# A change to a kernel

A Trainium2 kernel in Tile for eight cores. Each change is traced through the code before it is run; then its result is given, and at the end why.

## The kernel

This version passes the check below. Lines that stand in the diff are not repeated here, as marked.

~~~python
import concourse.bass as bass
import concourse.tile as tile
from concourse import mybir
F32 = mybir.dt.float32
BF16 = mybir.dt.bfloat16
AF = mybir.ActivationFunctionType
OP = mybir.AluOpType
AX = mybir.AxisListType
PSUM = bass.MemoryType.PSUM
P = 128
D = 256
H = 16
HD = 16
E = 8
F = 512
C = 128
EPS = 1e-5
def input_shard_spec():
    ax = ("core_a", "core_b", "hbm")
    return {"x": (ax, None, None), "ctx_1024": (ax, None, None)}
def kernel(tc, ins, outs):
    nc = tc.nc
# ... lines 23 to 28 stand in the diff
        act = st.enter_context(tc.tile_pool(name="act", bufs=1))
# ... lines 30 to 59 stand in the diff
            u_ = ctile(wpool, [P, 2, F], BF16, f"wu{e}")
            d_ = ctile(wpool, [P, 4, D], BF16, f"wd{e}")
            nc.sync.dma_start(out=g_[:], in_=ins["L0_ffn_kernel_gating_EDF"][e].rearrange("(k p) f -> p k f", p=P))
            nc.sync.dma_start(out=u_[:], in_=ins["L0_ffn_kernel_up_EDF"][e].rearrange("(k p) f -> p k f", p=P))
            nc.sync.dma_start(out=d_[:], in_=ins["L0_ffn_kernel_down_EFD"][e].rearrange("(k p) d -> p k d", p=P))
# ... lines 65 to 267 stand in the diff
                    for j in range(2):
# ... lines 269 to 312 stand in the diff
            cc.remote_dma_broadcast_einops(every[:], mine[:].rearrange("p b j d -> p (b j d)"), remote_sem=recv,
                                           repeat="R p f -> S p R f")
            cc.wait_inc(recv, 16, acquire=[every[:]])
        ov = out.rearrange("(r b) (p j) d -> b p r (j d)", b=2, j=2)
        for b in range(2):
            nc.sync.dma_start(out=ov[b], in_=every[:].rearrange("p r (b f) -> b p r f", b=2)[b])
~~~

## The check

Each version is built for the chip and then run in the instruction-level simulator with its race detector on. The run must end, and the outputs must be finite and agree with the reference within bounds. A version can fail by a data race, a semaphore race, a deadlock, NaN or inf, wrong values, a read of memory that it has not written, or a refusal by the build. The simulator fills memory that was never written with NaN and refuses most reads of bytes that still belong to an earlier tile. Tile gives a tile its slot at its first write; tiles of one tag take their slots in the order in which the code first writes them, while other ready work may be reordered; a deadlock over slots is found when the kernel is built.

## Change 1, to the kernel above

~~~diff
--- before.py
+++ after.py
@@ -23,6 +23,10 @@
     x, ctx = ins["x"], ins["ctx_1024"]
     out = outs[0]
     from contextlib import ExitStack
+    I32 = mybir.dt.int32
+    U32 = mybir.dt.uint32
+    F16 = mybir.dt.float16
+    ET = mybir.EngineType
     with ExitStack() as st:
         const = st.enter_context(tc.tile_pool(name="const", bufs=1))
         wpool = st.enter_context(tc.tile_pool(name="wpool", bufs=1))
@@ -30,30 +34,44 @@
         work = st.enter_context(tc.tile_pool(name="work", bufs=2))
         ps_s = st.enter_context(tc.tile_pool(name="ps_s", bufs=2, space=PSUM))
         ps_o = st.enter_context(tc.tile_pool(name="ps_o", bufs=1, space=PSUM))
-        ps_m = st.enter_context(tc.tile_pool(name="ps_m", bufs=1, space=PSUM))
+        ps_m = st.enter_context(tc.tile_pool(name="ps_m", bufs=2, space=PSUM))
         def ctile(pool, shape, dt, name):
             return pool.tile(shape, dt, name=name, tag=name)
+        def wtile(shape, dt, name, bufs=2):
+            return work.tile(shape, dt, name=name, tag=name, bufs=bufs)
+        def psum_m(shape, dt):
+            return ps_m.tile(shape, dt, name="pm", tag="m")
+        def psum_s(shape, dt=F32):
+            return ps_s.tile(shape, dt, name="sc", tag="sc")
+        def psum_o(shape=(P, 2, 512)):
+            return ps_o.tile(list(shape), F32, name="po", tag="po")
         xt = ctile(act, [P, 2, 2, D], BF16, "xt")
         ct = ctile(act, [P, 2, 2, D], BF16, "ct")
-        for b in range(2):
+        brow = ctile(const, [2, H, 32], BF16, "brow")
+        gt = ctile(const, [P, 2], BF16, "gt")
+        bvb = ctile(const, [P, D], BF16, "bvb")
+        wr = ctile(const, [P, 2, E], BF16, "wr")
+        w_in = {n: ctile(wpool, [P, 2, D], BF16, "raw" + n) for n in ("Wk", "Wq", "Wv")}
+        nc.vector.memset(brow[:], 0.0)
+        def ldw(n):
+            nc.scalar.dma_start(out=w_in[n][:], in_=ins["L0_xattn_" + n].rearrange("(k p) d -> p k d", p=P))
+        def ldx(b):
             nc.sync.dma_start(out=xt[:, b], in_=x[b].rearrange("(p j) d -> p j d", j=2))
+        def ldc(b):
             nc.sync.dma_start(out=ct[:, b], in_=ctx[b].rearrange("(p j) d -> p j d", j=2))
-        w_in = {}
-        for n in ("Wk", "Wq", "Wv"):
-            t = ctile(wpool, [P, 2, D], BF16, "raw" + n)
-            nc.scalar.dma_start(out=t[:], in_=ins["L0_xattn_" + n].rearrange("(k p) d -> p k d", p=P))
-            w_in[n] = t
-        brow = ctile(const, [2, H, 32], BF16, "brow")
-        nc.vector.memset(brow[:], 0.0)
-        nc.gpsimd.dma_start(out=brow[0:1, :, 0:HD], in_=ins["L0_xattn_bq"].rearrange("(o h i) -> o h i", o=1, h=H))
-        nc.gpsimd.dma_start(out=brow[1:2, :, 0:HD], in_=ins["L0_xattn_bk"].rearrange("(o h i) -> o h i", o=1, h=H))
-        bvb = ctile(const, [P, D], BF16, "bvb")
-        nc.gpsimd.dma_start(out=bvb[:], in_=ins["L0_xattn_bv"][:].partition_broadcast(P))
-        gt = ctile(const, [P, 2], BF16, "gt")
-        nc.gpsimd.dma_start(out=gt[:, 0:1], in_=ins["g_xattn"][:].partition_broadcast(P))
-        nc.gpsimd.dma_start(out=gt[:, 1:2], in_=ins["g_ffn"][:].partition_broadcast(P))
-        wr = ctile(const, [P, 2, E], BF16, "wr")
-        nc.gpsimd.dma_start(out=wr[:], in_=ins["L0_ffn_router_kernel_DE"].rearrange("(k p) e -> p k e", p=P))
+        ldx(0)
+        ldw("Wk")
+        ldc(0)
+        ldw("Wq")
+        nc.sync.dma_start(out=brow[0:1, :, 0:HD], in_=ins["L0_xattn_bq"].rearrange("(o h i) -> o h i", o=1, h=H))
+        nc.sync.dma_start(out=brow[1:2, :, 0:HD], in_=ins["L0_xattn_bk"].rearrange("(o h i) -> o h i", o=1, h=H))
+        ldw("Wv")
+        nc.sync.dma_start(out=gt[:, 0:1], in_=ins["g_xattn"][:].partition_broadcast(P))
+        ldx(1)
+        ldc(1)
+        nc.sync.dma_start(out=bvb[:], in_=ins["L0_xattn_bv"][:].partition_broadcast(P))
+        nc.sync.dma_start(out=gt[:, 1:2], in_=ins["g_ffn"][:].partition_broadcast(P))
+        nc.sync.dma_start(out=wr[:], in_=ins["L0_ffn_router_kernel_DE"].rearrange("(k p) e -> p k e", p=P))
         wg, wu, wd = [], [], []
         for e in range(E):
             g_ = ctile(wpool, [P, 2, F], BF16, f"wg{e}")
@@ -65,203 +83,248 @@
             wg.append(g_)
             wu.append(u_)
             wd.append(d_)
+        wqp = ctile(wpool, [P, 2, H, 32], BF16, "wqp")
+        wkp = ctile(wpool, [P, 2, H, 32], BF16, "wkp")
+        wvT = ctile(wpool, [P, 2, D], BF16, "wvT")
+        nc.vector.memset(wkp[:], 0.0)
+        nc.vector.memset(wqp[:], 0.0)
+        dume = ctile(const, [P, 1], F32, "dume")
+        nc.vector.memset(dume[:], 0.0)
+        nc.scalar.activation(dume[:], dume[:], AF.Exp)
         ident = ctile(const, [P, P], BF16, "ident")
         nc.gpsimd.memset(ident[:], 0.0)
         nc.gpsimd.affine_select(out=ident[:], in_=ident[:], compare_op=OP.not_equal, fill=1.0, base=0,
                                 pattern=[[-1, P]], channel_multiplier=1)
-        triu = ctile(const, [P, P], BF16, "triu")
-        nc.gpsimd.memset(triu[:], 1.0)
-        nc.gpsimd.affine_select(out=triu[:], in_=triu[:], compare_op=OP.is_gt, fill=0.0, base=0,
-                                pattern=[[1, P]], channel_multiplier=-1)
-        ones = ctile(const, [P, P], BF16, "ones")
-        nc.vector.memset(ones[:], 1.0)
-        iotac = ctile(const, [P, C], BF16, "iotac")
-        nc.gpsimd.iota(iotac[:], pattern=[[1, C]], base=0, channel_multiplier=0,
-                       allow_small_or_imprecise_dtypes=True)
         mhalf = ctile(const, [P, 2], F32, "mhalf")
         nc.gpsimd.memset(mhalf[:], -0.5)
+        va = ctile(act, [P, 2, 2, H, HD + 1], BF16, "va")
+        nc.gpsimd.memset(va[:, :, :, :, HD:HD + 1], 1.0)
         tg = ctile(const, [P, 2], F32, "tg")
-        nc.scalar.activation(tg[:], gt[:], AF.Tanh)
-        def layernorm(src_tiles, n, tagp):
-            mv = work.tile([P, n, 2], F32, name="mv", tag="mv" + tagp)
-            for i, s in enumerate(src_tiles):
-                bs = work.tile([P, 6], F32, name="bs", tag="bs")
-                nc.vector.bn_stats(out=bs[:], in_=s)
-                nc.vector.bn_aggr(out=mv[:, i, :], in_=bs[:])
-            ve = work.tile([P, n], F32, name="ve", tag="ve" + tagp)
+        def layernorm(srcs, tagp):
+            n = len(srcs)
+            mv = wtile([P, n, 2], F32, "mv" + tagp)
+            bs = wtile([P, n, 6], F32, "bs" + tagp)
+            for i, s in enumerate(srcs):
+                nc.vector.bn_stats(out=bs[:, i], in_=s)
+                nc.vector.bn_aggr(out=mv[:, i, :], in_=bs[:, i])
+            ve = wtile([P, n], F32, "ve" + tagp)
             nc.vector.tensor_scalar(out=ve[:], in0=mv[:, :, 1], scalar1=EPS, scalar2=None, op0=OP.add)
-            rs = work.tile([P, n], F32, name="rs", tag="rs" + tagp)
+            rs = wtile([P, n], F32, "rs" + tagp)
             nc.gpsimd.tensor_tensor(out=rs[:], in0=ve[:], in1=mhalf[:, 0:n], op=OP.pow)
             return mv, rs
-        def psum_m(shape, dt, tag="m", bufs=2):
-            return ps_m.tile(shape, dt, name="pm", tag=tag, bufs=bufs)
-        wqp = ctile(wpool, [P, 2, H, 32], BF16, "wqp")
-        wkp = ctile(wpool, [P, 2, H, 32], BF16, "wkp")
-        wvT = ctile(wpool, [P, 2, D], BF16, "wvT")
-        nc.gpsimd.memset(wqp[:], 0.0)
-        nc.gpsimd.memset(wkp[:], 0.0)
-        for n, dst in (("Wk", wkp), ("Wq", wqp), ("Wv", wvT)):
+        bqk = ctile(const, [P, 4, 2], F32, "bqk")
+        cT = ctile(act, [P, 2, 4, P], BF16, "cT")
+        xnT = ctile(act, [P, 2, 4, P], BF16, "xnT")
+        qT = ctile(act, [P, 2, 4, 2 * P], BF16, "qT")
+        kT = ctile(act, [P, 2, 4, 2 * P], BF16, "kT")
+        def w_transposes(n, dst, ev):
             pt = psum_m([P, 2, D], BF16)
             for dk in range(2):
                 for ek in range(2):
                     nc.tensor.transpose(out=pt[:, dk, ek * P:(ek + 1) * P],
                                         in_=w_in[n][:, ek, dk * P:(dk + 1) * P], identity=ident[:])
             if n == "Wv":
-                nc.vector.tensor_copy(out=dst[:], in_=pt[:])
+                ev(out=dst[:], in_=pt[:])
             else:
-                nc.vector.tensor_copy(out=dst[:, :, :, 0:HD], in_=pt[:].rearrange("p k (h i) -> p k h i", h=H))
+                ev(out=dst[:, :, :, 0:HD], in_=pt[:].rearrange("p k (h i) -> p k h i", h=H))
+        def xpose(src, b, dst, ev):
+            pt = psum_m([P, 2, 2, P], BF16)
+            for j in range(2):
+                for dk in range(2):
+                    nc.tensor.transpose(out=pt[:, dk, j], in_=src[:, j, dk * P:(dk + 1) * P], identity=ident[:])
+            ev(out=dst[:, :, 2 * b:2 * b + 2], in_=pt[:])
+        def proj(b, dst, wp, src, bi, alloc, ng, engs):
+            for g0 in range(0, 4, ng):
+                pp = alloc([P, ng, 2 * P], F32)
+                for gg in range(ng):
+                    g = g0 + gg
+                    for dk in range(2):
+                        nc.tensor.matmul(pp[:, gg], lhsT=wp[:, dk, 4 * g:4 * g + 4].rearrange("p h i -> p (h i)"),
+                                         rhs=src[:, dk, 2 * b:2 * b + 2].rearrange("p j t -> p (j t)"),
+                                         start=(dk == 0), stop=(dk == 1))
+                for gg in range(ng):
+                    g = g0 + gg
+                    if engs[g] == "v":
+                        nc.vector.tensor_scalar(out=dst[:, b, g], in0=pp[:, gg], scalar1=bqk[:, g, bi:bi + 1],
+                                                scalar2=None, op0=OP.add)
+                    else:
+                        nc.scalar.activation(dst[:, b, g], pp[:, gg], AF.Identity, bias=bqk[:, g, bi:bi + 1])
+        def ln1(b):
+            mv, rs = layernorm([xt[:, b, j] for j in range(2)], "1")
+            xn = wtile([P, 2, D], BF16, "xn")
+            for j in range(2):
+                nc.vector.tensor_scalar(out=xn[:, j], in0=xt[:, b, j], scalar1=mv[:, j, 0:1],
+                                        scalar2=rs[:, j:j + 1], op0=OP.subtract, op1=OP.mult)
+            return xn
+        def vproj(b):
+            pv = psum_m([P, 2, D], F32)
+            for j in range(2):
+                for dk in range(2):
+                    nc.tensor.matmul(pv[:, j], lhsT=cT[:, dk, 2 * b + j], rhs=wvT[:, dk],
+                                     start=(dk == 0), stop=(dk == 1))
+            nc.vector.tensor_scalar(out=va[:, b, :, :, 0:HD], in0=pv[:].rearrange("p j (h i) -> p j h i", h=H),
+                                    scalar1=tg[:, 0:1], scalar2=None, op0=OP.mult)
+        vcopy = nc.vector.tensor_copy
+        def acopy(out, in_):
+            nc.scalar.copy(out=out, in_=in_)
+        xn0 = ln1(0)
+        w_transposes("Wk", wkp, acopy)
+        xpose(ct[:, 0], 0, cT, acopy)
+        w_transposes("Wq", wqp, vcopy)
         pb = psum_m([P, 4, 2], BF16)
         for g in range(4):
             nc.tensor.transpose(out=pb[:, g, :], in_=brow[:, 4 * g:4 * g + 4, :].rearrange("o h i -> o (h i)"),
                                 identity=ident[0:2, 0:2])
-        bqk = ctile(const, [P, 4, 2], F32, "bqk")
-        nc.vector.tensor_copy(out=bqk[:], in_=pb[:])
-        xnT = ctile(act, [P, 2, 4, P], BF16, "xnT")
-        cT = ctile(act, [P, 2, 4, P], BF16, "cT")
-        qT = ctile(act, [P, 2, 4, 2 * P], BF16, "qT")
-        kT = ctile(act, [P, 2, 4, 2 * P], BF16, "kT")
-        va = ctile(act, [P, 2, 2, H, HD + 1], BF16, "va")
-        nc.gpsimd.memset(va[:, :, :, :, HD:HD + 1], 1.0)
-        for b in range(2):
-            mv, rs = layernorm([xt[:, b, j] for j in range(2)], 2, "1")
-            xn = work.tile([P, 2, D], BF16, name="xn", tag="xn")
-            for j in range(2):
-                nc.vector.tensor_scalar(out=xn[:, j], in0=xt[:, b, j], scalar1=mv[:, j, 0:1],
-                                        scalar2=rs[:, j:j + 1], op0=OP.subtract, op1=OP.mult)
-            pt = psum_m([P, 2, 2, P], BF16)
-            for j in range(2):
-                for dk in range(2):
-                    nc.tensor.transpose(out=pt[:, dk, j], in_=ct[:, b, j, dk * P:(dk + 1) * P], identity=ident[:])
-            nc.vector.tensor_copy(out=cT[:, :, 2 * b:2 * b + 2], in_=pt[:])
-            pt = psum_m([P, 2, 2, P], BF16)
-            for j in range(2):
-                for dk in range(2):
-                    nc.tensor.transpose(out=pt[:, dk, j], in_=xn[:, j, dk * P:(dk + 1) * P], identity=ident[:])
-            nc.scalar.copy(out=xnT[:, :, 2 * b:2 * b + 2], in_=pt[:])
-            for (dst, wp, src, bi) in ((kT, wkp, cT, 1), (qT, wqp, xnT, 0)):
-                for g2 in range(2):
-                    pp = psum_m([P, 2, 2 * P], F32)
-                    for gg in range(2):
-                        g = g2 * 2 + gg
-                        for dk in range(2):
-                            nc.tensor.matmul(pp[:, gg], lhsT=wp[:, dk, 4 * g:4 * g + 4].rearrange("p h i -> p (h i)"),
-                                             rhs=src[:, dk, 2 * b:2 * b + 2].rearrange("p j t -> p (j t)"),
-                                             start=(dk == 0), stop=(dk == 1))
-                    for gg in range(2):
-                        g = g2 * 2 + gg
-                        if bi == 1:
-                            nc.vector.tensor_scalar(out=dst[:, b, g], in0=pp[:, gg], scalar1=bqk[:, g, bi:bi + 1],
-                                                    scalar2=None, op0=OP.add)
-                        else:
-                            nc.scalar.activation(dst[:, b, g], pp[:, gg], AF.Identity, bias=bqk[:, g, bi:bi + 1])
-            pv = psum_m([P, 2, D], F32)
-            for j in range(2):
-                for dk in range(2):
-                    nc.tensor.matmul(pv[:, j], lhsT=cT[:, dk, 2 * b + j], rhs=wvT[:, dk],
-                                     start=(dk == 0), stop=(dk == 1))
-            nc.vector.tensor_copy(out=va[:, b, :, :, 0:HD], in_=pv[:].rearrange("p j (h i) -> p j h i", h=H))
-        tbv = ctile(const, [P, D], F32, "tbv")
-        nc.vector.tensor_scalar(out=tbv[:], in0=bvb[:], scalar1=tg[:, 0:1], scalar2=None, op0=OP.mult)
-        xb = ctile(act, [P, 2, 2, D], F32, "xb")
-        for b in range(2):
-            for j in range(2):
-                nc.gpsimd.tensor_tensor(out=xb[:, b, j], in0=xt[:, b, j], in1=tbv[:], op=OP.add)
+        vcopy(out=bqk[:], in_=pb[:])
+        xpose(xn0, 0, xnT, vcopy)
+        proj(0, kT, wkp, cT, 1, psum_s, 4, "svvv")
+        proj(0, qT, wqp, xnT, 0, psum_s, 4, "vsss")
+        w_transposes("Wv", wvT, vcopy)
+        nc.scalar.activation(tg[:, 0:1], gt[:, 0:1], AF.Tanh)
+        vproj(0)
         x1 = ctile(act, [P, 2, 2, D], F32, "x1")
         mine = ctile(act, [P, 2, 2, D], BF16, "mine")
+        xb = ctile(act, [P, 2, 2, D], F32, "xb")
         def attention(b):
-            po = [ps_o.tile([P, H, HD + 1], F32, name=f"po{j}", tag=f"po{j}") for j in range(2)]
+            po = psum_o()
+            pov = po[:, :, 0:H * (HD + 1)].rearrange("p j (h i) -> p j h i", h=H)
             for hp in range(8):
                 g, hh = divmod(hp * 2, 4)
-                sc = ps_s.tile([P, 2, 2, 2 * P], F32, name="sc", tag="sc")
+                sc = psum_s([P, 2, 2, 2 * P])
                 for kt in range(2):
                     for i in range(2):
                         r = 32 * (hh + i)
                         nc.tensor.matmul(sc[:, i, kt], lhsT=kT[r:r + 32, b, g, kt * P:(kt + 1) * P],
                                          rhs=qT[r:r + 32, b, g, :], start=True, stop=True)
-                pr = work.tile([P, 2, 2, 2 * P], BF16, name="pr", tag="pr", bufs=3)
+                pr = wtile([P, 2, 2, 2 * P], BF16, "pr", 3)
                 nc.scalar.activation(pr[:], sc[:], AF.Exp, scale=0.25)
                 for i in range(2):
                     h = hp * 2 + i
                     for j in range(2):
                         for kt in range(2):
-                            nc.tensor.matmul(po[j][:, h], lhsT=pr[:, i, kt, j * P:(j + 1) * P], rhs=va[:, b, kt, h],
+                            nc.tensor.matmul(pov[:, j, h], lhsT=pr[:, i, kt, j * P:(j + 1) * P], rhs=va[:, b, kt, h],
                                              start=(kt == 0), stop=(kt == 1))
-            for j in range(2):
-                rl = work.tile([P, H], F32, name="rl", tag="rl")
-                nc.vector.reciprocal(out=rl[:], in_=po[j][:, :, HD])
-                nc.vector.tensor_scalar(out=rl[:], in0=rl[:], scalar1=tg[:, 0:1], scalar2=None, op0=OP.mult)
-                at = work.tile([P, H, HD], F32, name="at", tag="at")
-                nc.vector.tensor_tensor(out=at[:], in0=po[j][:, :, 0:HD],
-                                        in1=rl[:].unsqueeze(2).to_broadcast([P, H, HD]), op=OP.mult)
-                nc.vector.tensor_tensor(out=x1[:, b, j], in0=at[:].rearrange("p h i -> p (h i)"), in1=xb[:, b, j],
-                                        op=OP.add)
-        def moe(b):
-            mv, rs = layernorm([x1[:, b, j] for j in range(2)], 2, "2")
-            hi = work.tile([P, 2, D], BF16, name="hi", tag="hi")
-            lo = work.tile([P, 2, D], BF16, name="lo", tag="lo")
-            xf = work.tile([P, 2, D], F32, name="xf", tag="xf")
-            for j in range(2):
-                nc.vector.tensor_scalar(out=xf[:, j], in0=x1[:, b, j], scalar1=mv[:, j, 0:1],
+            rl = wtile([P, 2, H], F32, "rl")
+            nc.vector.reciprocal(out=rl[:], in_=pov[:, :, :, HD])
+            at = wtile([P, 2, H, HD], F32, "at")
+            nc.vector.tensor_tensor(out=at[:], in0=pov[:, :, :, 0:HD],
+                                    in1=rl[:].unsqueeze(3).to_broadcast([P, 2, H, HD]), op=OP.mult)
+            nc.vector.tensor_tensor(out=x1[:, b], in0=at[:].rearrange("p j h i -> p j (h i)"), in1=xb[:, b],
+                                    op=OP.add)
+        tbv = ctile(const, [P, D], F32, "tbv")
+        nc.gpsimd.tensor_scalar(out=tbv[:], in0=bvb[:], scalar1=tg[:, 0:1], scalar2=None, op0=OP.mult)
+        for b in range(2):
+            for j in range(2):
+                nc.gpsimd.tensor_tensor(out=xb[:, b, j], in0=xt[:, b, j], in1=tbv[:], op=OP.add)
+        attention(0)
+        xn1 = ln1(1)
+        xpose(ct[:, 1], 1, cT, vcopy)
+        xpose(xn1, 1, xnT, vcopy)
+        proj(1, kT, wkp, cT, 1, psum_m, 2, "vvvv")
+        proj(1, qT, wqp, xnT, 0, psum_m, 2, "vvvv")
+        vproj(1)
+        identf = ctile(const, [P, P], F32, "identf")
+        nc.gpsimd.tensor_copy(out=identf[:], in_=ident[:])
+        onesf = ctile(const, [P, P], F32, "onesf")
+        nc.gpsimd.memset(onesf[:], 1.0 / D)
+        tri = ctile(const, [P, P], BF16, "tri")
+        nc.gpsimd.memset(tri[:], 1.0)
+        nc.gpsimd.affine_select(out=tri[:], in_=tri[:], compare_op=OP.is_gt, fill=0.0, base=0,
+                                pattern=[[1, P]], channel_multiplier=-1)
+        nc.gpsimd.affine_select(out=tri[:], in_=tri[:], compare_op=OP.not_equal, fill=512.0, base=0,
+                                pattern=[[-1, P]], channel_multiplier=1)
+        ones = ctile(const, [P, P], BF16, "ones")
+        nc.gpsimd.memset(ones[:], 1.0)
+        iotac = ctile(const, [P, C], F16, "iotac")
+        nc.gpsimd.iota(iotac[:], pattern=[[1, C]], base=512, channel_multiplier=0,
+                       allow_small_or_imprecise_dtypes=True)
+        iota8 = ctile(const, [P, E], F32, "iota8")
+        nc.gpsimd.iota(iota8[:], pattern=[[1, E]], base=0, channel_multiplier=0,
+                       allow_small_or_imprecise_dtypes=True)
+        wrc = ctile(const, [P, 2, E], F32, "wrc")
+        wrf = ctile(const, [P, 2, E], F32, "wrf")
+        nc.gpsimd.tensor_copy(out=wrf[:], in_=wr[:])
+        pwm = psum_m([P, E], F32)
+        for dk in range(2):
+            nc.tensor.matmul(pwm[:], lhsT=onesf[:], rhs=wrf[:, dk], start=(dk == 0), stop=(dk == 1))
+        nc.vector.tensor_tensor(out=wrc[:], in0=wrf[:], in1=pwm[:].unsqueeze(1).to_broadcast([P, 2, E]),
+                                op=OP.subtract)
+        attention(1)
+        nc.scalar.activation(tg[:, 1:2], gt[:, 1:2], AF.Tanh)
+        def route(b):
+            R = {}
+            ptf = psum_m([P, 2, 2, P], F32)
+            for j in range(2):
+                for dk in range(2):
+                    nc.tensor.transpose(out=ptf[:, dk, j], in_=x1[:, b, j, dk * P:(dk + 1) * P], identity=identf[:])
+            x1T = wtile([P, 2, 2, P], F32, "x1T")
+            vcopy(out=x1T[:], in_=ptf[:])
+            pl = psum_m([P, 2, E], F32)
+            for j in range(2):
+                for dk in range(2):
+                    nc.tensor.matmul(pl[:, j], lhsT=x1T[:, dk, j], rhs=wrc[:, dk], start=(dk == 0), stop=(dk == 1))
+            mv, rs = layernorm([x1[:, b, j] for j in range(2)], "2")
+            lg = wtile([P, 2, E], F32, "lg")
+            vcopy(out=lg[:], in_=pl[:])
+            mx = wtile([P, 2, 8], F32, "mx")
+            ix = wtile([P, 2, 8], U32, "ix")
+            for j in range(2):
+                nc.vector.max(out=mx[:, j], in_=lg[:, j])
+                nc.vector.max_index(out=ix[:, j], in_max=mx[:, j], in_values=lg[:, j])
+            ixf = wtile([P, 2, 2], F32, "ixf")
+            vcopy(out=ixf[:], in_=ix[:, :, 0:2])
+            E12 = wtile([P, 2, 2, E], F32, "E12")
+            nc.vector.tensor_tensor(out=E12[:].rearrange("p j k e -> p (j k) e"),
+                                    in0=iota8[:].unsqueeze(1).to_broadcast([P, 4, E]),
+                                    in1=ixf[:].rearrange("p j k -> p (j k)").unsqueeze(2).to_broadcast([P, 4, E]),
+                                    op=OP.is_equal)
+            m2 = wtile([P, 2, E], BF16, "m2")
+            nc.vector.tensor_tensor(out=m2[:], in0=E12[:, :, 0], in1=E12[:, :, 1], op=OP.add)
+            pp = psum_m([P, 3, E], F32)
+            nc.tensor.matmul(pp[:, 0], lhsT=tri[:], rhs=m2[:, 0], start=True, stop=True)
+            nc.tensor.matmul(pp[:, 1], lhsT=ones[:], rhs=m2[:, 0], start=True, stop=False)
+            nc.tensor.matmul(pp[:, 1], lhsT=tri[:], rhs=m2[:, 1], start=False, stop=True)
+            for j in range(2):
+                nc.tensor.matmul(pp[:, 2], lhsT=ones[:], rhs=m2[:, j], start=(j == 0), stop=(j == 1))
+            pos = wtile([P, 3, E], F32, "pos")
+            vcopy(out=pos[:], in_=pp[:])
+            S = wtile([P, 2, E, C], BF16, "S")
+            for e in range(E):
+                for j in range(2):
+                    nc.vector.tensor_scalar(out=S[:, j, e], in0=iotac[:], scalar1=pos[:, j, e:e + 1], scalar2=None,
+                                            op0=OP.is_equal)
+            hi = wtile([P, 2, D], BF16, "hi")
+            for j in range(2):
+                nc.vector.tensor_scalar(out=hi[:, j], in0=x1[:, b, j], scalar1=mv[:, j, 0:1],
                                         scalar2=rs[:, j:j + 1], op0=OP.subtract, op1=OP.mult)
-            nc.vector.tensor_copy(out=hi[:], in_=xf[:])
-            nc.vector.tensor_tensor(out=lo[:], in0=xf[:], in1=hi[:], op=OP.subtract)
-            hlT = work.tile([P, 2, 2, 2, P], BF16, name="hlT", tag="hlT")
-            for s, src in enumerate((hi, lo)):
-                pt = psum_m([P, 2, 2, P], BF16)
-                for j in range(2):
-                    for dk in range(2):
-                        nc.tensor.transpose(out=pt[:, dk, j], in_=src[:, j, dk * P:(dk + 1) * P], identity=ident[:])
-                nc.vector.tensor_copy(out=hlT[:, s], in_=pt[:])
-            pl = psum_m([P, 2, E], F32)
-            for j in range(2):
-                for i, (s, dk) in enumerate(((0, 0), (0, 1), (1, 0), (1, 1))):
-                    nc.tensor.matmul(pl[:, j], lhsT=hlT[:, s, dk, j], rhs=wr[:, dk], start=(i == 0), stop=(i == 3))
-            lg = work.tile([P, 2, E], F32, name="lg", tag="lg")
-            nc.vector.tensor_copy(out=lg[:], in_=pl[:])
-            mx = work.tile([P, 2, 8], F32, name="mx", tag="mx")
-            for j in range(2):
-                nc.vector.max(out=mx[:, j], in_=lg[:, j])
-            es = work.tile([P, 2, 8], F32, name="es", tag="es")
-            nc.vector.tensor_tensor(out=es[:], in0=mx[:], in1=mx[:, :, 0:1].to_broadcast([P, 2, 8]), op=OP.subtract)
-            nc.scalar.activation(es[:], es[:], AF.Exp)
-            p1 = work.tile([P, 2], F32, name="p1", tag="p1")
+            zz = wtile([P, 2, 8], F32, "zz")
+            nc.gpsimd.tensor_tensor(out=zz[:], in0=mx[:], in1=mx[:, :, 0:1].to_broadcast([P, 2, 8]), op=OP.subtract)
+            nc.gpsimd.tensor_tensor(out=zz[:], in0=zz[:], in1=rs[:].unsqueeze(2).to_broadcast([P, 2, 8]), op=OP.mult)
+            tz = wtile([P, 2, 8], F32, "tz")
+            nc.scalar.activation(tz[:], zz[:], AF.Tanh, scale=0.5)
+            dn = wtile([P, 2, 8], F32, "dn")
+            nc.vector.tensor_scalar(out=dn[:], in0=tz[:], scalar1=-1.0, scalar2=1.0, op0=OP.mult, op1=OP.add)
+            nc.vector.reciprocal(out=dn[:], in_=dn[:])
+            es = wtile([P, 2, 8], F32, "es")
+            nc.vector.scalar_tensor_tensor(out=es[:], in0=tz[:], scalar=1.0, in1=dn[:], op0=OP.add, op1=OP.mult)
+            p1 = wtile([P, 2], F32, "p1")
             nc.vector.tensor_reduce(out=p1[:], in_=es[:], axis=AX.X, op=OP.add)
             nc.vector.reciprocal(out=p1[:], in_=p1[:])
-            dd = work.tile([P, 2], F32, name="dd", tag="dd")
+            dd = wtile([P, 2], F32, "dd")
             nc.vector.scalar_tensor_tensor(out=dd[:], in0=es[:, :, 1], scalar=-1.0, in1=p1[:], op0=OP.add, op1=OP.mult)
-            th = work.tile([P, 2], F32, name="th", tag="th")
+            th = wtile([P, 2], F32, "th")
             nc.scalar.activation(th[:], dd[:], AF.Tanh, scale=-0.5)
-            w2 = work.tile([P, 2], F32, name="w2", tag="w2")
-            nc.vector.tensor_scalar(out=w2[:], in0=th[:], scalar1=-0.5, scalar2=0.5, op0=OP.mult, op1=OP.add)
-            m2 = work.tile([P, 2, E], BF16, name="m2", tag="m2")
-            nc.vector.tensor_tensor(out=m2[:], in0=lg[:], in1=mx[:, :, 1:2].to_broadcast([P, 2, E]), op=OP.is_ge)
-            m1 = work.tile([P, 2, E], F32, name="m1", tag="m1")
-            nc.vector.tensor_tensor(out=m1[:], in0=lg[:], in1=mx[:, :, 0:1].to_broadcast([P, 2, E]), op=OP.is_ge)
-            wt = work.tile([P, 2, E], BF16, name="wt", tag="wt")
-            ta = work.tile([P, 2, E], F32, name="ta", tag="ta")
-            nc.vector.tensor_tensor(out=ta[:], in0=m1[:], in1=th[:].unsqueeze(2).to_broadcast([P, 2, E]), op=OP.mult)
-            tb = work.tile([P, 2, E], F32, name="tb", tag="tb")
-            nc.vector.tensor_tensor(out=tb[:], in0=m2[:], in1=w2[:].unsqueeze(2).to_broadcast([P, 2, E]), op=OP.mult)
-            nc.vector.tensor_tensor(out=wt[:], in0=ta[:], in1=tb[:], op=OP.add)
-            pp = psum_m([P, 2, E], F32)
-            nc.tensor.matmul(pp[:, 0], lhsT=triu[:], rhs=m2[:, 0], start=True, stop=True)
-            nc.tensor.matmul(pp[:, 1], lhsT=ones[:], rhs=m2[:, 0], start=True, stop=False)
-            nc.tensor.matmul(pp[:, 1], lhsT=triu[:], rhs=m2[:, 1], start=False, stop=True)
-            po_ = work.tile([P, 2, E], F32, name="po_", tag="po_")
-            nc.vector.scalar_tensor_tensor(out=po_[:], in0=pp[:], scalar=1.0, in1=m2[:], op0=OP.add, op1=OP.mult)
-            posm = work.tile([P, 2, E], BF16, name="posm", tag="posm")
-            nc.vector.tensor_scalar(out=posm[:], in0=po_[:], scalar1=-1.0, scalar2=None, op0=OP.add)
-            S = work.tile([P, 2, E, C], BF16, name="S", tag="S")
-            for j in range(2):
-                nc.vector.tensor_tensor(out=S[:, j], in0=iotac[:].unsqueeze(1).to_broadcast([P, E, C]),
-                                        in1=posm[:, j].unsqueeze(2).to_broadcast([P, E, C]), op=OP.is_equal)
-            pw = psum_m([P, E], F32)
-            for e in range(E):
-                for j in range(2):
-                    nc.tensor.matmul(pw[:, e:e + 1], lhsT=S[:, j, e], rhs=wt[:, j, e:e + 1], start=(j == 0), stop=(j == 1))
-            wsl = work.tile([P, E], F32, name="wsl", tag="wsl")
-            nc.vector.tensor_copy(out=wsl[:], in_=pw[:])
-            xg = work.tile([P, 2, E, C], BF16, name="xg", tag="xg")
+            w12 = wtile([P, 2, 2], F32, "w12")
+            nc.gpsimd.tensor_scalar(out=w12[:, :, 0], in0=th[:], scalar1=0.5, scalar2=0.5, op0=OP.mult, op1=OP.add)
+            nc.gpsimd.tensor_scalar(out=w12[:, :, 1], in0=th[:], scalar1=-0.5, scalar2=0.5, op0=OP.mult, op1=OP.add)
+            wa = wtile([P, 2, 2, E], F32, "wa")
+            nc.gpsimd.tensor_tensor(out=wa[:].rearrange("p j k e -> p (j k) e"),
+                                    in0=E12[:].rearrange("p j k e -> p (j k) e"),
+                                    in1=w12[:].rearrange("p j k -> p (j k)").unsqueeze(2).to_broadcast([P, 4, E]),
+                                    op=OP.mult)
+            wt = wtile([P, 2, E], BF16, "wt")
+            nc.gpsimd.tensor_tensor(out=wt[:], in0=wa[:, :, 0], in1=wa[:, :, 1], op=OP.add)
+            xg = wtile([P, 2, E, C], BF16, "xg")
             for eg in range(2):
                 for m in range(2):
                     pg = psum_m([P, 4, C], F32)
@@ -269,44 +332,54 @@
                         nc.tensor.matmul(pg[:].rearrange("p e c -> p (e c)"), lhsT=hi[:, j, m * P:(m + 1) * P],
                                          rhs=S[:, j, 4 * eg:4 * eg + 4].rearrange("p e c -> p (e c)"),
                                          start=(j == 0), stop=(j == 1))
-                    nc.any.tensor_copy(out=xg[:, m, 4 * eg:4 * eg + 4], in_=pg[:])
-            ST = work.tile([P, E, 2, P], BF16, name="ST", tag="ST")
+                    (vcopy if m == 0 else acopy)(out=xg[:, m, 4 * eg:4 * eg + 4], in_=pg[:])
+            pw = psum_m([P, E], F32)
+            for e in range(E):
+                for j in range(2):
+                    nc.tensor.matmul(pw[:, e:e + 1], lhsT=S[:, j, e], rhs=wt[:, j, e:e + 1], start=(j == 0), stop=(j == 1))
+            wsl = wtile([P, E], F32, "wsl")
+            vcopy(out=wsl[:], in_=pw[:])
+            R.update(xg=xg, S=S, wsl=wsl, pos=pos)
+            return R
+        def scat_t(R):
+            ST = wtile([P, E, 2, P], BF16, "ST")
             for eg in range(2):
                 pt = psum_m([P, 4, 2, P], BF16)
                 for ei in range(4):
                     for j in range(2):
-                        nc.tensor.transpose(out=pt[:, ei, j], in_=S[:, j, 4 * eg + ei], identity=ident[:])
-                nc.any.tensor_copy(out=ST[:, 4 * eg:4 * eg + 4], in_=pt[:])
-            ys = work.tile([P, E, D], BF16, name="ys", tag="ys")
+                        nc.tensor.transpose(out=pt[:, ei, j], in_=R["S"][:, j, 4 * eg + ei], identity=ident[:])
+                (vcopy if eg else acopy)(out=ST[:, 4 * eg:4 * eg + 4], in_=pt[:])
+            R["ST"] = ST
+        def experts(b, R):
+            xg, wsl = R["xg"], R["wsl"]
+            ys = wtile([P, E, D], BF16, "ys")
             for e in range(E):
-                pg = psum_m([P, 4, C], F32)
-                for f in range(4):
-                    for dk in range(2):
-                        nc.tensor.matmul(pg[:, f], lhsT=wg[e][:, dk, f * P:(f + 1) * P], rhs=xg[:, dk, e],
-                                         start=(dk == 0), stop=(dk == 1))
-                sg = work.tile([P, 4, C], BF16, name="sg", tag="sg", bufs=3)
-                nc.scalar.activation(sg[:], pg[:], AF.Silu)
-                pu = psum_m([P, 4, C], F32)
-                for f in range(4):
-                    for dk in range(2):
-                        nc.tensor.matmul(pu[:, f], lhsT=wu[e][:, dk, f * P:(f + 1) * P], rhs=xg[:, dk, e],
-                                         start=(dk == 0), stop=(dk == 1))
-                hT = work.tile([P, 4, C], BF16, name="hT", tag="hT", bufs=3)
-                nc.vector.tensor_tensor(out=hT[:], in0=pu[:], in1=sg[:], op=OP.mult)
+                pgu = psum_s([P, 2, 4, C])
+                for gu, w in ((0, wg), (1, wu)):
+                    for f in range(4):
+                        for dk in range(2):
+                            nc.tensor.matmul(pgu[:, gu, f], lhsT=w[e][:, dk, f * P:(f + 1) * P], rhs=xg[:, dk, e],
+                                             start=(dk == 0), stop=(dk == 1))
+                sg = wtile([P, 4, C], BF16, "sg", 3)
+                nc.scalar.activation(sg[:], pgu[:, 0], AF.Silu)
+                hT = wtile([P, 4, C], BF16, "hT", 3)
+                nc.vector.tensor_tensor(out=hT[:], in0=pgu[:, 1], in1=sg[:], op=OP.mult)
                 py = psum_m([P, D], F32)
                 for f in range(4):
                     nc.tensor.matmul(py[:], lhsT=hT[:, f], rhs=wd[e][:, f], start=(f == 0), stop=(f == 3))
                 nc.scalar.activation(ys[:, e], py[:], AF.Copy, scale=wsl[:, e:e + 1])
-            for j in range(2):
-                pf = psum_m([P, D], F32)
+            pf = psum_o()
+            for j in range(2):
                 for e in range(E):
-                    nc.tensor.matmul(pf[:], lhsT=ST[:, e, j], rhs=ys[:, e], start=(e == 0), stop=(e == E - 1))
-                nc.vector.scalar_tensor_tensor(out=mine[:, b, j], in0=pf[:], scalar=tg[:, 1:2], in1=x1[:, b, j],
+                    nc.tensor.matmul(pf[:, j, 0:D], lhsT=R["ST"][:, e, j], rhs=ys[:, e], start=(e == 0), stop=(e == E - 1))
+                nc.vector.scalar_tensor_tensor(out=mine[:, b, j], in0=pf[:, j, 0:D], scalar=tg[:, 1:2], in1=x1[:, b, j],
                                                op0=OP.mult, op1=OP.add)
-        attention(0)
-        attention(1)
-        moe(0)
-        moe(1)
+        R0 = route(0)
+        scat_t(R0)
+        R1 = route(1)
+        experts(0, R0)
+        scat_t(R1)
+        experts(1, R1)
         every = ctile(act, [P, 8, 1024], BF16, "every")
         with tc.collective(replica_groups=[list(range(8))], shared_outs=[every[:]], sems=1) as cc:
             (recv,) = cc.sems
~~~

### Trace

1. The diff, hunk by hunk.
- Hunk 1: dtype names `I32`, `U32`, `F16`, `ET`.
- Hunk 2: `ps_m` gets `bufs=2` at pool level. New helpers `wtile`, `psum_s`, `psum_o`. Input loads are reordered, and the small ones (`brow`, `gt`, `bvb`, `wr`) move from gpsimd to sync.
- Hunk 3: the prologue is split into `w_transposes`, `xpose`, `proj`, `ln1` and `vproj`. `va` is scaled by `tg`. `po` becomes one two-bank tile. Batch 1's projections follow attention(0). New constants include `identf`, `onesf`, `tri`, `iotac` from 512, `iota8` and `wrc`. Routing is rewritten with `max_index` and `E12`.
- Hunk 4: `moe` becomes `route`, `scat_t` and `experts`. Gate and up share `pgu` in tag "sc", and `pf` uses tag "po".

2. PSUM banks. `sc` is [P,2,2,256] F32 = 4096 B = 2 banks, times 2 slots = 4. `proj` at ng=4 is 4*256*4 = 4096 B. `pgu` is 2*4*128*4 = 4096 B. `po` is 2*512*4 = 4096 B = 2 banks, one slot. Tag "m" peaks at 2048 B (`ptf`, `pg`, and `pt` [P,4,2,P] BF16), so 2 banks. The sum is 4+2+2 = 8, exactly the eight banks that exist. No matmul output crosses a bank: `pp[:, gg]` is 1024 B, `pgu[:, gu, f]` is 512 B, and `pov[:, j, h]` ends at 272*4 = 1088 B within bank j.

3. SBUF. Expert weights take 8*6144 = 49152 B, the other weights about 8 KiB, and `act` about 45 KiB including `every` at 16384. In `work`, `S`, `xg`, `ST` and `ys` take 4096*2 each = 32 KiB, with roughly 25 KiB for the rest. The total is far below about 208 KiB.

4. Small loads on sync. Does any of them cast? The Trainium skill's page on DMA gives casting to gpsimd only. `x`, `ctx` and the weights already load into BF16 tiles by sync or scalar, so those inputs are 16-bit. The dtypes of `bq`, `bk`, `bv`, the gates and the router are not printed. Their tiles are BF16 in both versions, and the old router code splits its activations into hi and lo but uses `wr` as it stands, which fits bf16 inputs. This cannot be closed from the printed lines; it remains a small risk.

5. `brow`: `nc.vector.memset(brow[:], 0.0)` is written before both row DMAs, so the overlap is ordered by Tile. The padding stays zero. `wkp` and `wqp` are memset before `w_transposes` fills columns 0..15, so `proj` reads no unwritten byte.

6. `proj(0, kT, ..., "svvv")`: ACT reads group 0 and DVE group 1 of the same bank. Is that a collision? They are regions of one tile, and Tile serializes two engines on one bank within a tensor. Accumulation groups within a bank run one after another (dk 0 start, dk 1 stop, then the next g), so a later start clears bits only of finished groups. `bqk` is copied before the first `proj`.

7. `tg`: `nc.scalar.activation(tg[:, 0:1], gt[:, 0:1], AF.Tanh)` precedes `vproj(0)` and `tbv`. `tg[:, 1:2]` is written before `experts` reads it. `va` columns 0..15 carry the factor tg while column 16 is 1.0, so the numerator is scaled and the denominator is not. That matches the removed `rl` multiplication.

8. Attention tail. `pov[:, :, :, 0:HD]` has free dims 2 (step 512), 16 (step 17), 16 (step 1), which are three dims, and `rl` is broadcast to the same shape. There is only one PSUM input per instruction (`rl` is in SBUF). `x1[:, b]` is [P,2,256], matching the `at` rearrangement. `xb[:, b]` is written by gpsimd from SBUF operands only.

9. Constants. `tri` is 1 where c > p, else 0; the second select puts 512 on the diagonal. Thus `pp[:, 0]` at c is the rank plus 512 if selected. For j=1 the `ones` matmul adds the j=0 total. Unselected rows hold at most 255, below 512. Selected rows match `iotac` 512..639 when the rank is below 128. Is 639 exact? In F16 integers reach 2048 exactly; BF16 would lose them, but `iotac` is F16 and `pos` F32. 512 itself is exact in BF16. Dropping at rank 128 agrees with the old code.

10. Logits. `onesf` is 1/256, so `pwm` is the column mean of `wr` on each partition, and `wrc` has zero-sum columns. Hence x1·wrc = (x1 − mean)·wr, lacking only the positive factor `rs`. The order of experts is unchanged, and `rs` is applied in `zz`. The transposes are F32 to F32 through `identf`, and both matmul operands are F32. Each of `onesf`, `wrf`, `identf` is written before its read.

11. Top two. `max` writes eight values sorted down; `max_index` writes `ix` U32 [P,8]; the first two become F32 in `ixf`. `E12` compares 4 rows of 8 against `iota8`, shapes [P,4,8] throughout. `m2` sums two one-hots.

12. Weights. With tz = tanh(z/2), (1+tz)/(1−tz) = e^z. z ≤ 0, so 1−tz ≥ 1 and no division by zero occurs. `dd` is p2−p1, `th` = tanh((p1−p2)/2), and the weights are 0.5±0.5·th. The old top entry, th + 0.5 − 0.5·th, is the same. All gpsimd operands here (`zz`, `w12`, `wa`, `wt`) are in SBUF.

13. Slots. Does anything held across `route(1)` block? `S`, `xg`, `wsl`, `ST` and `ys` each have two slots and exactly two generations, so nothing waits for a release. Tag "m" tiles are each read out soon after writing: `ptf` to `x1T`, `pl` to `lg`, `pp` to `pos`, `pg` to `xg`, `pw` to `wsl`. No copy out needs a later "m" tile. Tag "po" goes attention(0), attention(1), pf, pf, each drained by DVE ops that precede the next. Tag "sc" in `experts` frees after Silu and the `hT` multiply, neither needing a later "sc". No cycle appears.

14. Row tiles. The score matmuls of i=0 and i=1 lie in different row groups, and `sc[:, i]` is one bank each (2*256*4 = 2048 B), so they never share a bank. Other matmuls in those slots come after the earlier tile is released.

15. `experts`. `pgu[:, 0]` is bank 0 read by ACT and `pgu[:, 1]` is bank 1 read by DVE. `pf[:, j, 0:D]` puts each j in its own bank and accumulates e=0..7 unbroken. `mine` is written for both b before the collective, whose code is unchanged.

16. Weighing. No ordering fault, slot cycle, unwritten read or arithmetic change follows from the printed code. The riskiest new access is the `S` comparison with offset positions, closed by `iotac` being F16 and `pos` F32. What remains is the unprinted dtype of the small inputs and the build's acceptance of the new instructions. The forecast is a pass.

Verdict before the run: it passes the check (chance of passing: 83 in 100).

### Result

The version passed the check.

## Why change 1 passed

A near version read memory that it had not written, or went out of bounds:

~~~text
concourse.bass_interp.WorkerFailure: Worker process crashed during simulation: 1 (exit code 1), 2 (exit code 1), 3 (exit code 1), 4 (exit code 1), 5 (exit code 1), 6 (exit code 1), 7 (exit code 1), 8 (exit code 1)
Worker 1 raised RuntimeError: Attempt to read data for sbuf tensor xb_293 (id: 59) accessed memory that's uninitialized
(The other workers' errors are in this exception's `raised`, and on stderr.)
~~~

From that version to this one:

~~~diff
--- before.py
+++ after.py
@@ -212,5 +212,4 @@
             nc.vector.tensor_tensor(out=x1[:, b], in0=at[:].rearrange("p j h i -> p j (h i)"), in1=xb[:, b],
                                     op=OP.add)
-        attention(0)
         tbv = ctile(const, [P, D], F32, "tbv")
         nc.gpsimd.tensor_scalar(out=tbv[:], in0=bvb[:], scalar1=tg[:, 0:1], scalar2=None, op0=OP.mult)
@@ -218,4 +217,5 @@
             for j in range(2):
                 nc.gpsimd.tensor_tensor(out=xb[:, b, j], in0=xt[:, b, j], in1=tbv[:], op=OP.add)
+        attention(0)
         xn1 = ln1(1)
         xpose(ct[:, 1], 1, cT, vcopy)
~~~

The place most easily broken is the order in which the code writes `xb` and reads it. The tail of `attention(b)` ends with `in1=xb[:, b]`, and `xb` is filled only by `nc.gpsimd.tensor_tensor(out=xb[:, b, j], in0=xt[:, b, j], in1=tbv[:], op=OP.add)`.

Tile tracks dependencies from the accesses already traced. A read traced before any write has no producer to wait for, and a write traced later becomes at most something that must follow that read.

In the near version `attention(0)` stood before the `tbv` and `xb` lines, so its last add read bytes that nothing had written. The message names exactly that: tensor `xb_293`, "accessed memory that's uninitialized". The only lines that differ move the call.

In this version both batches of `xb` are written first, and `tbv` itself follows the write of `tg[:, 0:1]` and the load of `bvb`. The add into `x1` therefore waits for the Pool writes. The original kernel was protected likewise: its `xb` loop stood ahead of the definition of `attention`, and its calls came at the end.

The deciding rule comes from the code and the message, with Tile's tracking of read-after-write through access history.

On a chip. No chip run of this version is shown, and a pass in the simulator leaves that open.

The trace in hindsight. The forecast was right, but no step traced the line the near version breaks: step 8 says `xb[:, b]` is "written by gpsimd from SBUF operands only" and never places that write before `attention(0)`. The bank sum (4+2+2 = 8), the 4096 B tiles, the `po` end at 1088 B and the range 512 to 639 recount correctly.

Step 3's "about 45 KiB including `every`" for `act` recounts to five tiles of 2048 B (`xt`, `ct`, `cT`, `xnT`, `mine`), four of 4096 B (`qT`, `kT`, `x1`, `xb`), `va` at 2176 B and `every` at 16384 B, 45184 B or about 44 KiB, so it stands. Step 1 has slips of description: `ET` is `mybir.EngineType` and not a dtype, and the definition of `route` already begins in hunk 3. Neither slip bears on the verdict.

Step 4 rested on unprinted input dtypes; the pass settles that the build accepts the sync loads. Step 16's doubt about new instructions is settled for the build and simulator only.

To carry over. When a helper that closes over tiles is called earlier in a reordered Tile kernel, check that each captured tile that it reads without writing it first, here `xb`, is written in program order before the call and not merely before the definition's other uses.
